# Fusion layer: token mixing, gated linear attention, MLP and quantised gated feed-forward

A Trainium2 kernel in raw Bass, and a series of changes to it. Each change is traced through the code, then its result is given.

The kernel handles 16 batch items as 8 pairs, with two slots per pair, and each engine runs its own instruction stream of hardware loops over the pairs. A first loop computes the mixing, attention and MLP stages and keeps each item in `h2`. After a maximum over all items sets a scale, a second loop normalises and rounds into `zi`, transposes it through PSUM into `xq` and forms the gated product in `hidden`. A second maximum sets the scale for a third loop, which rounds into `hq`, multiplies by `wdT`, adds `h2` and sends the rows out from `outbuf`. Counting semaphores order everything across engines: `j + 1` waits for a slot's new data, and `i * 2` waits until the preceding round has released a buffer.

## The inputs

The reference program's inputs, by name, type and shape:

~~~text
x: float32 [16, 64, 256, 4]
txt: float32 [16, 77, 256]
L0_tok_Wq_w: float32 [64, 64]
L0_tok_Wq_b: float32 [64]
L0_tok_Wk_w: float32 [64, 64]
L0_tok_Wk_b: float32 [64]
L0_tok_Wv_w: float32 [64, 64]
L0_tok_Wv_b: float32 [64]
L0_tok_w_bias: float32 [256, 256]
L0_tok_out_w: float32 [256, 256]
L0_tok_out_b: float32 [256]
L0_tok_ln_g: float32 [256]
L0_tok_ln_b: float32 [256]
L0_tok_local_mask: bool [256, 256]
L0_attn_ln1_w: float32 [256]
L0_attn_ln1_b: float32 [256]
L0_attn_Wq: float32 [256, 256]
L0_attn_Wk: float32 [256, 256]
L0_attn_Wv: float32 [256, 256]
L0_attn_Wg: float32 [256, 256]
L0_attn_Wgk1: float32 [256, 16]
L0_attn_Wgk2: float32 [16, 256]
L0_attn_bgk2: float32 [256]
L0_attn_rms_w: float32 [64]
L0_attn_Wo: float32 [256, 256]
L0_attn_ln2_w: float32 [256]
L0_attn_ln2_b: float32 [256]
L0_attn_W1: float32 [256, 768]
L0_attn_b1: float32 [768]
L0_attn_W2: float32 [768, 256]
L0_attn_b2: float32 [256]
L0_ffn_clip_x: float32 [1]
L0_ffn_clip_down: float32 [1]
L0_ffn_w_gate: float32 [704, 256]
L0_ffn_w_up: float32 [704, 256]
L0_ffn_w_down: float32 [256, 704]
~~~

## The kernel

This version passes the check below. Parts that the changes do not touch are left out, as marked.

~~~python
import concourse.bass as bass
from concourse import mybir
from contextlib import ExitStack
F32 = mybir.dt.float32
BF16 = mybir.dt.bfloat16
U8 = mybir.dt.uint8
ALU = mybir.AluOpType
ACT = mybir.ActivationFunctionType
AX = mybir.AxisListType
P = 128
B = 16
C = 64
L = 256
H = 4
TXT = 77
T = L + TXT
TP = 3 * P
D = H * C
KC = D // P
TILES = 3
TILE = [(0, P), (P, P), (2 * P, TXT)]
MID = [a + n // 2 for a, n in TILE]
HID = 3 * D
MC = HID // P
FF = 704
FC = FF // P
FH = FF - FC * P
NU = 2 * FC + 1
GLN = 16.0
QMAX = 127.0
MAGIC = 1.5 * 2.0 ** 23
EPS = 1e-5
PAIRS = B // 2
SLOTS = (0, 1)
def fusion_layer(nc, A, out):
    ctx = ExitStack()
    with ctx:
        def sb(name, shape, dt=F32):
            return ctx.enter_context(nc.sbuf_tensor(name, shape, dt))
        def sem(name):
            return ctx.enter_context(nc.semaphore(name))
        ident = sb("ident", [P, P])
        causal = sb("causal", [P, P])
        headblk = sb("headblk", [P, P])
        headmean = sb("headmean", [P, P])
        ones = sb("ones", [P, P])
        epsc = sb("epsc", [P, 1])
        cols = sb("cols", [P, 6, KC])
        b1c = sb("b1c", [P, MC])
        wgT = sb("wgT", [P, KC, FF], BF16)
        wuT = sb("wuT", [P, KC, FF], BF16)
        wdT = sb("wdT", [P, FC + 1, D], BF16)
        identb = sb("identb", [P, P], BF16)
        gsc = sb("gsc", [P, 3, FC + 1])
        ginv = sb("ginv", [P, 3 * (FC + 1)])
        sdrow = sb("sdrow", [P, D])
        clips = sb("clips", [P, 2])
        sigc = sb("sigc", [P, 2])
        sc = sb("sc", [P, 6])
        c12 = sb("c12", [P, 2, FC + 1])
        poolc = sb("poolc", [P, 2 * TILES])
        n_w = 8 * KC * D + KC * HID + MC * D
        wts = sb("wts", [P, n_w])
        taken = [0]
        def weight(k, n):
            a = wts[:, taken[0]:taken[0] + k * n].rearrange("p (k n) -> p k n", k=k)
            taken[0] += k * n
            return a
        Wq, Wk, Wv, Wg, Wo, Wgk, out_w = [weight(KC, D) for _ in range(7)]
        ew = weight(2, L)
        W1 = weight(KC, HID)
        W2 = weight(MC, D)
        h2 = sb("h2", [P, B, TILES, D])
        mv2 = sb("mv2", [P, B, TILES, 2])
        r2 = sb("r2", [P, B, TILES])
        za = sb("za", [P, B * TILES])
        zb = sb("zb", [P, B * TILES])
        zmax = sb("zmax", [P, B])
        hmax = sb("hmax", [P, PAIRS])
        hid_n = PAIRS * NU * T
        arena = sb("arena", [P, hid_n])
        used = [0]
        def work(shape, at=None):
            n = 1
            for k in shape[1:]:
                n *= k
            if at is None:
                at = used[0]
                used[0] += n
            a = arena[:shape[0], at:at + n]
            if len(shape) == 3:
# ... lines 92 to 146 left out
        assert used[0] <= hid_n, used[0]
        hidden = arena[:].rearrange("p (r u t) -> p r u t", r=PAIRS, u=NU)
        late = [0]
        def later(k, n, dt=F32):
            words = (k * n * (2 if dt == BF16 else 4) + 3) // 4
            a = wts[:, late[0]:late[0] + words]
            late[0] += words
            assert late[0] <= n_w, late[0]
            return (a if dt == F32 else a.bitcast(dt)).rearrange("p (a b) -> p a b", a=k)
# ... lines 156 to 164 left out
        PS = [ctx.enter_context(nc.psum_tensor(f"bank{b}", [P, 512], F32)) for b in range(8)]
        names = """const_ready w_ready wraw_ready kv_done ek_ready eq_ready ekv_ready nd_done
# ... lines 167 to 174 left out
            prep_pe prep_dve prep_act prep_pool
            zmax_ready zscale_ready zab_ready zy_ready zr_ready zi_ready zt_done xq_ready gu_done
            silu_ready hidn_ready hmax_ready sh_ready hy_ready hi_ready hq_ready dn_done ot_ready of_ready
            amax_ready""".split()
        S = {n: sem(n) for n in names}
        x_ready = [sem(f"x_ready{s}") for s in SLOTS]
        txt_ready = [sem(f"txt_ready{s}") for s in SLOTS]
        out_done = [sem(f"out_done{s}") for s in SLOTS]
        class Sems:
            pass
        E = Sems()
# ... lines 186 to 188 left out
        N_CONST = 22
        PREP_DVE = 9
        PREP_PE = 6
# ... lines 192 to 203 left out
        def _(sp):
            def const(dst, src):
                sp.dma_start(dst, src).then_inc(E.const_ready, 16)
            const(raw_g[:, 0:FC, :], A["w_gate"][0:FC * P, :].rearrange("(a p) b -> p a b", p=P))
            const(raw_g[0:FH, FC, :], A["w_gate"][FC * P:FF, :])
            const(raw_g[FH:P, FC, :], A["w_gate"][FC * P:FF, :])
            const(raw_u[:, 0:FC, :], A["w_up"][0:FC * P, :].rearrange("(a p) b -> p a b", p=P))
            const(raw_u[0:FH, FC, :], A["w_up"][FC * P:FF, :])
            const(raw_u[FH:P, FC, :], A["w_up"][FC * P:FF, :])
            const(raw_d, A["w_down"].rearrange("(a p) b -> p a b", p=P))
            const(raw_m.rearrange("p (a b) -> p a b", a=2), A["w_biasT"].rearrange("(a p) b -> p a b", p=P))
            const(raw_mask, A["maskT"].rearrange("(a p) b -> p a b", p=P))
            const(raw_k1, A["Wgk1T"])
            const(raw_k2, A["Wgk2"])
            const(ident[:], A["ident"])
            const(headblk[:], A["headblk"])
            const(causal[:], A["causal"])
            const(clips[:], A["clips"])
            const(w_kv, A["w_kv"])
            const(w_q, A["w_q"])
            const(w_res, A["w_res"])
            const(ln_g, A["ln_g"].partition_broadcast(P))
            const(ln_b, A["ln_b"].partition_broadcast(P))
            const(b2row, A["b2"].partition_broadcast(P))
            const(cols[:], A["cols"])
            for dst, n in ((Wq, "Wq"), (Wk, "Wk"), (Wv, "Wv"), (Wg, "Wg"), (Wo, "Wo"), (out_w, "out_w"),
                           (W1, "W1"), (W2, "W2")):
                sp.dma_start(dst, A[n].rearrange("(k p) n -> p k n", p=P)).then_inc(E.w_ready, 16)
            sp.dma_start(b1c[:], A["b1"]).then_inc(E.w_ready, 16)
            sp.wait_ge(E.prep_dve, PREP_DVE)
            for s in SLOTS:
                sp.dma_start(slots[s].x[0:C, :], A["x"][s * C:(s + 1) * C, :]).then_inc(x_ready[s], 16)
                sp.dma_start(slots[s].h1[0:TXT, 2, :], A["txt"][s * TXT:(s + 1) * TXT, :]).then_inc(txt_ready[s], 16)
            with sp.Fori(0, PAIRS - 1) as i:
                for s in SLOTS:
                    j = i * 2 + s
                    sp.wait_ge(E.h0_done, j + 1)
                    sp.dma_start(slots[s].x[0:C, :], A["x"][bass.ds((j + 2) * C, C), :]).then_inc(x_ready[s], 16)
                for s in SLOTS:
                    j = i * 2 + s
                    sp.wait_ge(E.slot_free, j + 3)
                    sp.dma_start(slots[s].h1[0:TXT, 2, :],
                                 A["txt"][bass.ds((j + 2) * TXT, TXT), :]).then_inc(txt_ready[s], 16)
            with sp.Fori(0, PAIRS) as i:
                for b in SLOTS:
                    j = i * 2 + b
                    sp.wait_ge(E.of_ready, j + 1)
                    ob = outbuf[b]
                    sp.dma_start(out[bass.ds(j * T, L), :].rearrange("(t p) f -> p t f", p=P),
                                 ob[:, 0:2, :]).then_inc(out_done[b], 16)
                    sp.dma_start(out[bass.ds(j * T + L, TXT), :], ob[0:TXT, 2, :]).then_inc(out_done[b], 16)
            for b in SLOTS:
                sp.wait_ge(out_done[b], 32 * PAIRS)
        @block.tensor
        def _(pe):
            mm = nc.tensor.matmul
            pe.wait_ge(E.const_ready, 16 * N_CONST)
            for m in range(KC):
                last = mm(PS[0][:, m * D:(m + 1) * D], raw_k1[:, m * P:(m + 1) * P], raw_k2, start=True, stop=True)
            last.then_inc(E.prep_pe, 1)
            pe.wait_ge(E.prep_dve, 6)
            for n, src in enumerate((qb, qu)):
                ps = PS[2 + 2 * n:4 + 2 * n]
                for kc in range(KC):
                    o = ps[kc][:, 0:FF // 2].bitcast(BF16)
                    for a in range(FC + 1):
                        rows = P if a < FC else FH
                        last = nc.tensor.transpose(o[:, a * P:a * P + rows], src[0:rows, a, kc * P:(kc + 1) * P],
                                                   identb[0:rows, 0:rows])
                last.then_inc(E.prep_pe, 1)
            for a in range(FC + 1):
                rows = P if a < FC else FH
                o = PS[6 + a // 3][0:rows, (a % 3) * P:(a % 3 + 1) * P].bitcast(BF16)
                for k in range(2):
                    last = nc.tensor.transpose(o[:, k * P:(k + 1) * P], qd[:, k, a * P:a * P + rows], identb[:])
            last.then_inc(E.prep_pe, 1)
            o = PS[1][FH:P, 0:P].bitcast(BF16)
            for k in range(2):
                last = nc.tensor.transpose(o[:, k * P:(k + 1) * P], qd[:, k, FC * P:FF], identb[:])
            last.then_inc(E.prep_pe, 1)
            pe.wait_ge(E.prep_act, 3)
            for k in range(2):
                last = mm(PS[0][:, k * P:(k + 1) * P], ones[:], dg[:, k, :], start=True, stop=True)
# ... lines 287 to 291 left out
            with pe.Fori(0, PAIRS) as i:
                J = [i * 2 + s for s in SLOTS]
# ... lines 294 to 325 left out
                for s in SLOTS:
                    w, j, bk = slots[s], J[s], PS[4 * s:4 * s + 4]
                    pe.wait_ge(E.u_ready, j + 1)
                    for c in range(KC):
                        for t, (t0, n) in enumerate(TILE):
                            last = nc.tensor.transpose(bk[2 * c][:, t0:t0 + n], w.u[0:n, t, c * P:(c + 1) * P],
                                                       ident[0:n, 0:n])
# ... lines 333 to 426 left out
                for s in SLOTS:
                    w, j, bk = slots[s], J[s], PS[4 * s:4 * s + 4]
                    pe.wait_ge(E.u2_ready, j + 1)
                    for c in range(KC):
                        for t, (t0, n) in enumerate(TILE):
                            last = nc.tensor.transpose(bk[1 + 2 * c][:, t0:t0 + n], w.u2[0:n, t, c * P:(c + 1) * P],
                                                       ident[0:n, 0:n])
                    last.then_inc(E.u2t_done, 1)
                for g in range(MC // 2):
                    for s in SLOTS:
                        w, j, bk = slots[s], J[s], PS[4 * s:4 * s + 4]
                        if g == 0:
                            pe.wait_ge(E.xn2a_ready, j + 1)
                            pe.wait_ge(E.xn2v_ready, j + 1)
                        if g == 2:
                            pe.wait_ge(E.hl_ready, i * 2 * MC + s * 2 + 2)
                        for m in (2 * g, 2 * g + 1):
                            for k in range(KC):
                                last = mm(bk[(0, 2, 1, 3, 0, 2)[m]][:, 0:T], W1[:, k, m * P:(m + 1) * P],
                                          w.xn2[:, k, 0:T], start=(k == 0), stop=(k == KC - 1))
                            last.then_inc(E.w1_done, 1)
                for s in SLOTS:
                    w, j, bk = slots[s], J[s], PS[4 * s:4 * s + 4]
                    pe.wait_ge(E.hid_ready, i * MC + 2 * (MC // 2 - 1) + s + 1)
                    for t, (t0, n) in enumerate(TILE):
                        for k in range(MC):
                            last = mm(bk[1 + 2 * (t // 2)][0:n, (t % 2) * D:(t % 2 + 1) * D], w.hid[:, k, t0:t0 + n],
                                      W2[:, k, :], start=(k == 0), stop=(k == MC - 1))
                    last.then_inc(E.w2_done, 1)
            with pe.Fori(0, PAIRS) as i:
                for b in SLOTS:
                    j = i * 2 + b
                    pe.wait_ge(E.zi_ready, j + 1)
                    pe.wait_ge(E.xq_ready, i * 2)
                    o = PS[6 + b][:].bitcast(BF16).rearrange("p (k t) -> p k t", k=2)
                    for c in range(KC):
                        for t in range(TILES):
                            last = nc.tensor.transpose(o[:, c, t * P:(t + 1) * P], zi[b][:, t, c * P:(c + 1) * P],
                                                       identb[:])
                    last.then_inc(E.zt_done, 1)
                pe.wait_ge(E.xq_ready, i * 2 + 2)
                for u in range(NU):
                    n = i * NU + u
                    pe.wait_ge(E.hidn_ready, n + (u < 2))
                    gb, ub = PS[2 * (u % 3)], PS[2 * (u % 3) + 1]
                    for w_, bank in ((wgT, gb), (wuT, ub)):
                        for b in ((0, 1) if u == NU - 1 else (u // FC,)):
                            a = FC if u == NU - 1 else u % FC
                            rows = slice(FH * b, FH * b + FH) if u == NU - 1 else slice(0, P)
                            for k in range(KC):
                                last = mm(bank[rows, 0:T], w_[:, k, a * P:min(FF, (a + 1) * P)], xq[b][:, k, 0:T],
                                          start=(k == 0), stop=(k == KC - 1))
                    last.then_inc(E.gu_done, 1)
            with pe.Fori(0, PAIRS) as i:
                pe.wait_ge(E.hq_ready, i + 1)
                for b in SLOTS:
                    j = i * 2 + b
                    pe.wait_ge(E.ot_ready, i * 2)
                    for t, (t0, n) in enumerate(TILE):
                        o = PS[2 * b + t // 2][0:n, (t % 2) * D:(t % 2 + 1) * D]
                        for a in range(FC):
                            mm(o, hq[:, b * FC + a, t0:t0 + n], wdT[:, a, :], start=(a == 0), stop=False)
                        rows = slice(FH * b, FH * b + FH)
                        last = mm(o, hq[rows, NU - 1, t0:t0 + n], wdT[rows, FC, :], start=False, stop=True)
                    last.then_inc(E.dn_done, 1)
        @block.scalar
        def _(act):
            a_ = nc.scalar.activation
            act.wait_ge(E.const_ready, 16 * N_CONST)
            act.wait_ge(E.prep_dve, 1)
            a_(ew.rearrange("p a b -> p (a b)"), raw_m, ACT.Exp).then_inc(E.prep_act, 1)
            a_(sigc[:], clips[:], ACT.Exp, scale=-1.0).then_inc(E.prep_act, 1)
            act.wait_ge(E.prep_pe, 1)
            nc.scalar.copy(Wgk.rearrange("p a b -> p (a b)"), PS[0][:]).then_inc(E.prep_act, 1)
            nc.scalar.mul(headmean[:], headblk[:], 1.0 / C).then_inc(E.prep_act, 1)
            act.wait_ge(E.prep_dve, PREP_DVE)
            act.wait_ge(E.prep_pool, 1)
            act.wait_ge(E.prep_pe, PREP_PE)
            act.wait_ge(E.w_ready, 16 * 9)
            with act.Fori(0, PAIRS) as i:
                J = [i * 2 + s for s in SLOTS]
                for s in SLOTS:
                    w, j, bk = slots[s], J[s], PS[4 * s:4 * s + 4]
                    act.wait_ge(E.kv_done, j + 1)
                    for t in range(2):
                        last = a_(w.ek[:, t, :].rearrange("p (h d) -> p h d", h=H),
                                  bk[t][:].rearrange("p (h e d) -> p h e d", h=H, e=2)[:, :, 0, :], ACT.Exp)
                    last.then_inc(E.ek_ready, 1)
# ... lines 515 to 564 left out
                    a_(w.sq, w.sq, ACT.Exp).then_inc(E.X_ready, 1)
                for s in SLOTS:
                    w, j, bk = slots[s], J[s], PS[4 * s:4 * s + 4]
                    act.wait_ge(E.u2t_done, j + 1)
                    a_(w.xn2[:, 0, 0:T], bk[1][:, 0:T], ACT.Identity, bias=cols[:, 5, 0:1],
                       scale=cols[:, 4, 0:1]).then_inc(E.xn2a_ready, 1)
                for g in range(MC // 2):
                    for s in SLOTS:
                        w, j, bk = slots[s], J[s], PS[4 * s:4 * s + 4]
                        for m in (2 * g, 2 * g + 1):
                            act.wait_ge(E.w1_done, i * 2 * MC + (2 * g + s) * 2 + m % 2 + 1)
                            a_(w.hid[:, m, 0:T], bk[(0, 2, 1, 3, 0, 2)[m]][:, 0:T], ACT.Identity,
                               bias=b1c[:, m:m + 1]).then_inc(E.hl_ready, 1)
                    for s in SLOTS if g else ():
                        w = slots[s]
                        act.wait_ge(E.lk_ready, i * MC + 2 * (g - 1) + s + 1)
                        hh = w.hid[:, 2 * g - 2:2 * g, :]
                        a_(hh, hh, ACT.Square).then_inc(E.hid_ready, 1)
                for s in SLOTS:
                    w = slots[s]
                    act.wait_ge(E.lk_ready, i * MC + MC - 2 + s + 1)
                    a_(w.hid[:, MC - 2:MC, :], w.hid[:, MC - 2:MC, :], ACT.Square).then_inc(E.hid_ready, 1)
                for s in SLOTS:
                    w, j = slots[s], J[s]
                    act.wait_ge(E.h2_ready, j + 1)
                    nc.scalar.copy(h2[:, j, :, :], w.x1).then_inc(E.h2_kept, 1)
            with act.Fori(0, PAIRS) as i:
                for b in SLOTS:
                    j = i * 2 + b
                    act.wait_ge(E.zab_ready, 1)
                    act.wait_ge(E.zr_ready, i * 2)
                    for t in range(TILES):
                        last = a_(zy[b][:, t, :], h2[:, j, t, :], ACT.Identity, bias=zb[:, bass.ds(j * TILES + t, 1)],
                                  scale=za[:, bass.ds(j * TILES + t, 1)])
                    last.then_inc(E.zy_ready, 1)
                for b in SLOTS:
                    j = i * 2 + b
                    act.wait_ge(E.zt_done, j + 1)
                    o = PS[6 + b][:].bitcast(BF16).rearrange("p (k t) -> p k t", k=2)
                    nc.scalar.copy(xq[b][:, :, 0:T], o[:, :, 0:T]).then_inc(E.xq_ready, 1)
                for u in range(NU):
                    n = i * NU + u
                    act.wait_ge(E.gu_done, n + 1)
                    act.wait_ge(E.hidn_ready, n + (u < 2))
                    a = FC if u == NU - 1 else u % FC
                    a_(sg[u % 3], PS[2 * (u % 3)][:, 0:T], ACT.Silu, scale=c12[:, 0, a:a + 1]).then_inc(E.silu_ready, 1)
            with act.Fori(0, PAIRS) as i:
                act.wait_ge(E.sh_ready, 1)
                a_(hidden[:, i, :, :], hidden[:, i, :, :], ACT.Copy, scale=sc[:, 5:6], bias=MAGIC).then_inc(E.hy_ready, 1)
        @block.vector
        def _(dve):
            v = nc.vector
            ts_, stt, tt = v.tensor_scalar, v.scalar_tensor_tensor, v.tensor_tensor
            v.memset(ones[:], 1.0)
            v.memset(epsc[:], EPS)
            dve.wait_ge(E.const_ready, 16 * N_CONST)
            tt(raw_m, raw_m, raw_mask.rearrange("p a b -> p (a b)"), ALU.mult).then_inc(E.prep_dve, 1)
            for n, src in enumerate((raw_g, raw_u)):
                last = v.tensor_reduce(gsc[:, n, :], src, AX.X, ALU.max, apply_absolute_value=True)
            v.memset(gsc[:, 2, :], 1.0).then_inc(E.prep_dve, 1)
            dve.wait_ge(E.prep_dve, 2)
            v.tensor_reduce(gsc[:, 2, 0:2], raw_d, AX.X, ALU.max, apply_absolute_value=True).then_inc(E.prep_dve, 1)
            dve.wait_ge(E.prep_dve, 3)
            g2 = gsc[:].rearrange("p a b -> p (a b)")
            v.reciprocal(ginv[:], g2)
            v.tensor_copy(identb[:], ident[:]).then_inc(E.prep_dve, 1)
            dve.wait_ge(E.prep_dve, 4)
            for n, src in enumerate((raw_g, raw_u, raw_d)):
                for a in range(FC + 1 if n < 2 else 2):
                    ts_(src[:, a, :], src[:, a, :], ginv[:, n * (FC + 1) + a:n * (FC + 1) + a + 1], QMAX, ALU.mult, ALU.mult)
# ... lines 635 to 645 left out
            dve.wait_ge(E.prep_pe, 3)
            for n, dst in enumerate((wgT, wuT)):
                for kc in range(KC):
                    v.tensor_copy(dst[:, kc, :], PS[2 + 2 * n + kc][:, 0:FF // 2].bitcast(BF16))
# ... lines 650 to 666 left out
            def stats(w, sem_st, sem_mv, sem_pw, j, srcs, twice=False):
                n = len(srcs)
                for t, src in enumerate(srcs):
                    last = v.bn_stats(w.st[:, t, :], src)
                last.then_inc(sem_st, 1)
# ... lines 672 to 682 left out
            with dve.Fori(0, PAIRS) as i:
                J = [i * 2 + s for s in SLOTS]
# ... lines 685 to 729 left out
                for s in SLOTS:
# ... lines 731 to 742 left out
                    for (t0, n), mid in zip(TILE, MID):
                        tt(w.ga[:, :, t0:t0 + n], w.gp[:, :, t0:t0 + n],
                           w.gp[:, :, mid:mid + 1].to_broadcast([P, KC, n]), ALU.subtract)
                    for n, (a, b) in enumerate(((0, 1), (0, 2), (1, 2))):
                        last = tt(w.cd[:, :, n:n + 1], w.gp[:, :, MID[a]:MID[a] + 1], w.gp[:, :, MID[b]:MID[b] + 1],
                                  ALU.subtract)
# ... lines 749 to 769 left out
                for s in SLOTS:
# ... lines 771 to 779 left out
                    tt(w.S[:, 1, :, :], w.S[:, 1, :, :], w.S[:, 2, :, :], ALU.add).then_inc(E.S2_ready, 1)
                for c, (t0, n) in enumerate(TILE):
                    for s in SLOTS:
                        w, j, bk = slots[s], J[s], PS[4 * s:4 * s + 4]
# ... lines 784 to 835 left out
                    stats(w, E.st3_ready, E.mv3_ready, E.pw3_ready, j, [w.x1[:, t, :] for t in range(TILES)])
                for s in SLOTS:
                    w, j, bk = slots[s], J[s], PS[4 * s:4 * s + 4]
                    dve.wait_ge(E.r3_ready, j + 1)
                    for t in range(TILES):
                        n = TILE[t][1]
                        last = ts_(w.h1[0:n, t, :], w.x1[0:n, t, :], w.mv[0:n, t, 0:1], w.rs[0:n, 0, t:t + 1],
                                   ALU.subtract, ALU.mult)
                    v.tensor_copy(mv2[:, j, :, :], w.mv)
                    v.tensor_copy(r2[:, j, :], w.rs[:, 0, :]).then_inc(E.z_ready, 1)
                    dve.wait_ge(E.z_ready, j + 1)
                    v.tensor_reduce(zmax[:, bass.ds(j, 1)], w.h1.rearrange("p a b -> p (a b)"), AX.X, ALU.max,
                                    apply_absolute_value=True).then_inc(E.slot_free, 1)
            dve.wait_ge(E.slot_free, B + 2)
            v.tensor_reduce(sc[:, 0:1], zmax[:], AX.X, ALU.max).then_inc(E.zmax_ready, 1)
            dve.wait_ge(E.amax_ready, 1)
            tt(sc[:, 2:3], sc[:, 1:2], sigc[:, 0:1], ALU.mult).then_inc(E.zscale_ready, 1)
            dve.wait_ge(E.zscale_ready, 1)
            v.reciprocal(sc[:, 3:4], sc[:, 2:3])
            for n in range(2):
                last = ts_(c12[:, n, :], gsc[:, n, :], sc[:, 2:3], None, ALU.mult)
            last.then_inc(E.zscale_ready, 1)
            dve.wait_ge(E.zscale_ready, 2)
            ts_(za[:], r2[:].rearrange("p a b -> p (a b)"), sc[:, 3:4], None, ALU.mult).then_inc(E.zscale_ready, 1)
            dve.wait_ge(E.zscale_ready, 3)
            stt(zb[:], mv2[:].rearrange("p a b c -> p (a b) c")[:, :, 0], -1.0, za[:], ALU.mult, ALU.mult).then_inc(E.zab_ready, 1)
            with dve.Fori(0, PAIRS) as i:
                for b in SLOTS:
                    j = i * 2 + b
                    dve.wait_ge(E.zy_ready, j + 1)
                    dve.wait_ge(E.zt_done, i * 2)
                    ts_(zi[b], zy[b], MAGIC, MAGIC, ALU.add, ALU.subtract).then_inc(E.zr_ready, 1)
                    dve.wait_ge(E.zr_ready, j + 1)
                    ts_(zi[b], zi[b], QMAX, -QMAX - 1.0, ALU.min, ALU.max).then_inc(E.zi_ready, 1)
                for u in range(NU):
                    a = FC if u == NU - 1 else u % FC
                    dve.wait_ge(E.silu_ready, i * NU + u + 1)
                    stt(hidden[:, i, u, :], PS[2 * (u % 3) + 1][:, 0:T], c12[:, 1, a:a + 1], sg[u % 3],
                        ALU.mult, ALU.mult).then_inc(E.hidn_ready, 1)
                dve.wait_ge(E.hidn_ready, i * NU + NU + 2)
                v.tensor_reduce(hmax[:, bass.ds(i, 1)], hidden[:, i, :, :].rearrange("p u t -> p (u t)"), AX.X,
                                ALU.max, apply_absolute_value=True).then_inc(E.hmax_ready, 1)
            dve.wait_ge(E.hmax_ready, PAIRS)
            v.tensor_reduce(sc[:, 0:1], hmax[:], AX.X, ALU.max).then_inc(E.zmax_ready, 1)
            dve.wait_ge(E.amax_ready, 2)
            tt(sc[:, 4:5], sc[:, 1:2], sigc[:, 1:2], ALU.mult).then_inc(E.zscale_ready, 1)
            dve.wait_ge(E.zscale_ready, 4)
            v.reciprocal(sc[:, 5:6], sc[:, 4:5])
            ts_(sdrow[:], sdrow[:], sc[:, 4:5], None, ALU.mult).then_inc(E.sh_ready, 1)
            with dve.Fori(0, PAIRS) as i:
                dve.wait_ge(E.hy_ready, i + 1)
                dve.wait_ge(E.dn_done, i * 2)
                ts_(hq, hidden[:, i, :, :], MAGIC, QMAX, ALU.subtract, ALU.min).then_inc(E.hi_ready, 1)
                dve.wait_ge(E.hi_ready, i + 1)
                ts_(hq, hq, -QMAX - 1.0, None, ALU.max).then_inc(E.hq_ready, 1)
                for b in SLOTS:
                    j = i * 2 + b
                    dve.wait_ge(E.dn_done, j + 1)
                    dve.wait_ge(E.of_ready, i * 2)
                    dve.wait_ge(E.sh_ready, 1)
                    tt(otmp[b][:, 0:2, :], PS[2 * b][:].rearrange("p (a b) -> p a b", a=2), sdrow[:].unsqueeze(1).to_broadcast([P, 2, D]), ALU.mult)
                    tt(otmp[b][0:TXT, 2, :], PS[2 * b + 1][0:TXT, 0:D], sdrow[0:TXT, :], ALU.mult).then_inc(E.ot_ready, 1)
        @block.gpsimd
        def _(pool):
            g = nc.gpsimd
            g.memset(poolc[:], -0.5).then_inc(E.prep_pool, 1)
            pool.wait_ge(E.prep_pool, 1)
            pool.wait_ge(E.prep_dve, PREP_DVE)
            pool.wait_ge(E.const_ready, 16 * N_CONST)
            def rsqrt(w, n, sem_pw, sem_r, j):
                pool.wait_ge(sem_pw, j + 1)
                g.tensor_tensor(w.rs[:, 0, 0:n], w.pw[:, 0, 0:n], poolc[:, 0:n], ALU.pow).then_inc(sem_r, 1)
            with pool.Fori(0, PAIRS) as i:
                J = [i * 2 + s for s in SLOTS]
                for s in SLOTS:
                    rsqrt(slots[s], 2, E.pw0_ready, E.r0_ready, J[s])
                for s in SLOTS:
                    w, j = slots[s], J[s]
                    pool.wait_ge(E.hn_ready, j + 1)
                    g.tensor_tensor(w.hn, w.hn, ln_g.unsqueeze(1).to_broadcast([P, 2, D]), ALU.mult).then_inc(E.hg_ready, 1)
                    pool.wait_ge(E.hg_ready, j + 1)
                    g.tensor_tensor(w.h1[:, 0:2, :], w.hn, ln_b.unsqueeze(1).to_broadcast([P, 2, D]),
                                    ALU.add).then_inc(E.h1_ready, 1)
                for s in SLOTS:
                    w, j = slots[s], J[s]
                    pool.wait_ge(E.pw1_ready, j + 1)
                    g.tensor_tensor(w.rs.rearrange("p a b -> p (a b)"), w.pw.rearrange("p a b -> p (a b)"),
                                    poolc[:, 0:2 * TILES], ALU.pow).then_inc(E.r1_ready, 1)
                    pool.wait_ge(E.r1_ready, j + 1)
                    g.tensor_tensor(w.inv, w.rs[:, 1, :], w.pw[:, 0, :], ALU.mult).then_inc(E.hg2_ready, 1)
                    pool.wait_ge(E.hg2_ready, j + 1)
                    g.tensor_tensor(w.inv, w.inv, w.rs[:, 0, :], ALU.mult).then_inc(E.inv_ready, 1)
                for s in SLOTS:
                    w, j = slots[s], J[s]
                    pool.wait_ge(E.X_ready, j + 1)
                    pool.wait_ge(E.gw_ready, j + 1)
                    g.tensor_tensor(w.sq, w.sq, w.gw, ALU.mult).then_inc(E.xg_ready, 1)
                for s in SLOTS:
                    rsqrt(slots[s], TILES, E.pw2_ready, E.r2_ready, J[s])
                for s in SLOTS:
                    w, j = slots[s], J[s]
                    pool.wait_ge(E.u2_ready, j + 1)
                    g.tensor_tensor(w.x1, w.x1, w.h1, ALU.add).then_inc(E.xb_ready, 1)
                    pool.wait_ge(E.xb_ready, j + 1)
                    g.tensor_tensor(w.x1, w.x1, b2row.unsqueeze(1).to_broadcast([P, TILES, D]),
                                    ALU.add).then_inc(E.xh_ready, 1)
                for s in SLOTS:
                    rsqrt(slots[s], TILES, E.pw3_ready, E.r3_ready, J[s])
            for n in range(2):
                pool.wait_ge(E.zmax_ready, n + 1)
                g.partition_all_reduce(sc[:, 1:2], sc[:, 0:1], P, bass.bass_isa.ReduceOp.max).then_inc(E.amax_ready, 1)
            with pool.Fori(0, PAIRS) as i:
                for b in SLOTS:
                    j = i * 2 + b
                    pool.wait_ge(E.ot_ready, j + 1)
                    pool.wait_ge(out_done[b], i * 32)
                    g.tensor_tensor(outbuf[b][:, 0:2, :], otmp[b][:, 0:2, :], h2[:, j, 0:2, :], ALU.add)
                    g.tensor_tensor(outbuf[b][0:TXT, 2, :], otmp[b][0:TXT, 2, :], h2[0:TXT, j, 2, :],
                                    ALU.add).then_inc(E.of_ready, 1)
def kernel(**inputs):
    import numpy as np
    import concourse.bacc as bacc
    from concourse import mybir as mb
    from concourse.bass_utils import run_bass_kernel_spmd as run
    a = {k: np.asarray(v) for k, v in inputs.items()}
    tok = {k[7:]: v for k, v in a.items() if k.startswith("L0_tok_")}
    att = {k[8:]: v for k, v in a.items() if k.startswith("L0_attn_")}
    ffn = {k[7:]: v for k, v in a.items() if k.startswith("L0_ffn_")}
    def column(v):
        return v.reshape(-1, P).T
    eye = np.eye(P, dtype=np.float32)
    arrays = {
        "x": a["x"].reshape(B * C, L * H),
        "txt": a["txt"].reshape(B * TXT, D),
        "w_gate": ffn["w_gate"], "w_up": ffn["w_up"], "w_down": ffn["w_down"],
        "w_biasT": tok["w_bias"].T, "maskT": tok["local_mask"].T,
        "Wgk1T": att["Wgk1"].T, "Wgk2": att["Wgk2"],
        "ident": eye,
        "headblk": np.kron(np.eye(2, dtype=np.float32), np.ones((C, C), np.float32)),
        "causal": np.triu(np.ones((P, P), np.float32)),
        "clips": np.broadcast_to(np.concatenate([ffn["clip_x"], ffn["clip_down"]]), (P, 2)),
        "w_kv": np.concatenate([np.concatenate([tok["Wk_w"].T, tok["Wv_w"].T], axis=1),
                                np.concatenate([tok["Wk_b"], tok["Wv_b"]])[None]], axis=0),
        "w_q": np.concatenate([tok["Wq_w"].T, tok["Wq_b"][None]], axis=0),
        "w_res": np.concatenate([np.broadcast_to(np.eye(C, dtype=np.float32)[:, None], (C, H, C)),
                                 tok["out_b"].reshape(1, H, C)], axis=0),
# ... lines 982 to 989 left out
    for name, v in arrays.items():
        v = np.ascontiguousarray(v)
        feeds[f"in_{name}"] = v
        aps[name] = nc.dram_tensor(f"in_{name}", v.shape, mb.dt.from_np(v.dtype), kind="ExternalInput").ap()
    out = nc.dram_tensor("out_0", (B * T, D), mb.dt.float32, kind="ExternalOutput").ap()
# ... lines 995 to 998 left out
~~~

## The check

Each version is built for the chip and then run in the instruction-level simulator with its race detector on. The run must end, and the outputs must be finite and agree with the reference within bounds. A version can fail by a data race (a PSUM bank conflict among them), a semaphore race, a deadlock, NaN or inf, wrong values, a read of memory that it has not written, or a refusal by the build. The simulator fills memory that was never written with NaN and refuses most reads of bytes that still belong to an earlier tile.

## Change 1, to the kernel above

~~~diff
--- before.py
+++ after.py
@@ -58,6 +58,7 @@
         sigc = sb("sigc", [P, 2])
         sc = sb("sc", [P, 6])
         c12 = sb("c12", [P, 2, FC + 1])
+        poolz = sb("poolz", [P, 8])
         poolc = sb("poolc", [P, 2 * TILES])
         n_w = 8 * KC * D + KC * HID + MC * D
         wts = sb("wts", [P, n_w])
@@ -247,13 +248,13 @@
             with sp.Fori(0, PAIRS) as i:
                 for b in SLOTS:
                     j = i * 2 + b
-                    sp.wait_ge(E.of_ready, j + 1)
+                    sp.wait_ge(E.of_ready, j + 3)
                     ob = outbuf[b]
                     sp.dma_start(out[bass.ds(j * T, L), :].rearrange("(t p) f -> p t f", p=P),
                                  ob[:, 0:2, :]).then_inc(out_done[b], 16)
                     sp.dma_start(out[bass.ds(j * T + L, TXT), :], ob[0:TXT, 2, :]).then_inc(out_done[b], 16)
             for b in SLOTS:
-                sp.wait_ge(out_done[b], 32 * PAIRS)
+                sp.wait_ge(out_done[b], 32 * PAIRS + 32)
         @block.tensor
         def _(pe):
             mm = nc.tensor.matmul
@@ -457,14 +458,14 @@
                 for b in SLOTS:
                     j = i * 2 + b
                     pe.wait_ge(E.zi_ready, j + 1)
-                    pe.wait_ge(E.xq_ready, i * 2)
+                    pe.wait_ge(E.xq_ready, i * 2 + 2)
                     o = PS[6 + b][:].bitcast(BF16).rearrange("p (k t) -> p k t", k=2)
                     for c in range(KC):
                         for t in range(TILES):
                             last = nc.tensor.transpose(o[:, c, t * P:(t + 1) * P], zi[b][:, t, c * P:(c + 1) * P],
                                                        identb[:])
                     last.then_inc(E.zt_done, 1)
-                pe.wait_ge(E.xq_ready, i * 2 + 2)
+                pe.wait_ge(E.xq_ready, i * 2 + 4)
                 for u in range(NU):
                     n = i * NU + u
                     pe.wait_ge(E.hidn_ready, n + (u < 2))
@@ -481,7 +482,7 @@
                 pe.wait_ge(E.hq_ready, i + 1)
                 for b in SLOTS:
                     j = i * 2 + b
-                    pe.wait_ge(E.ot_ready, i * 2)
+                    pe.wait_ge(E.ot_ready, i * 2 + 2)
                     for t, (t0, n) in enumerate(TILE):
                         o = PS[2 * b + t // 2][0:n, (t % 2) * D:(t % 2 + 1) * D]
                         for a in range(FC):
@@ -592,14 +593,14 @@
                 for b in SLOTS:
                     j = i * 2 + b
                     act.wait_ge(E.zab_ready, 1)
-                    act.wait_ge(E.zr_ready, i * 2)
+                    act.wait_ge(E.zr_ready, i * 2 + 2)
                     for t in range(TILES):
                         last = a_(zy[b][:, t, :], h2[:, j, t, :], ACT.Identity, bias=zb[:, bass.ds(j * TILES + t, 1)],
                                   scale=za[:, bass.ds(j * TILES + t, 1)])
                     last.then_inc(E.zy_ready, 1)
                 for b in SLOTS:
                     j = i * 2 + b
-                    act.wait_ge(E.zt_done, j + 1)
+                    act.wait_ge(E.zt_done, j + 3)
                     o = PS[6 + b][:].bitcast(BF16).rearrange("p (k t) -> p k t", k=2)
                     nc.scalar.copy(xq[b][:, :, 0:T], o[:, :, 0:T]).then_inc(E.xq_ready, 1)
                 for u in range(NU):
@@ -863,9 +864,9 @@
                 for b in SLOTS:
                     j = i * 2 + b
                     dve.wait_ge(E.zy_ready, j + 1)
-                    dve.wait_ge(E.zt_done, i * 2)
+                    dve.wait_ge(E.zt_done, i * 2 + 2)
                     ts_(zi[b], zy[b], MAGIC, MAGIC, ALU.add, ALU.subtract).then_inc(E.zr_ready, 1)
-                    dve.wait_ge(E.zr_ready, j + 1)
+                    dve.wait_ge(E.zr_ready, j + 3)
                     ts_(zi[b], zi[b], QMAX, -QMAX - 1.0, ALU.min, ALU.max).then_inc(E.zi_ready, 1)
                 for u in range(NU):
                     a = FC if u == NU - 1 else u % FC
@@ -884,14 +885,14 @@
             ts_(sdrow[:], sdrow[:], sc[:, 4:5], None, ALU.mult).then_inc(E.sh_ready, 1)
             with dve.Fori(0, PAIRS) as i:
                 dve.wait_ge(E.hy_ready, i + 1)
-                dve.wait_ge(E.dn_done, i * 2)
+                dve.wait_ge(E.dn_done, i * 2 + 2)
                 ts_(hq, hidden[:, i, :, :], MAGIC, QMAX, ALU.subtract, ALU.min).then_inc(E.hi_ready, 1)
                 dve.wait_ge(E.hi_ready, i + 1)
                 ts_(hq, hq, -QMAX - 1.0, None, ALU.max).then_inc(E.hq_ready, 1)
                 for b in SLOTS:
                     j = i * 2 + b
-                    dve.wait_ge(E.dn_done, j + 1)
-                    dve.wait_ge(E.of_ready, i * 2)
+                    dve.wait_ge(E.dn_done, j + 3)
+                    dve.wait_ge(E.of_ready, i * 2 + 2)
                     dve.wait_ge(E.sh_ready, 1)
                     tt(otmp[b][:, 0:2, :], PS[2 * b][:].rearrange("p (a b) -> p a b", a=2), sdrow[:].unsqueeze(1).to_broadcast([P, 2, D]), ALU.mult)
                     tt(otmp[b][0:TXT, 2, :], PS[2 * b + 1][0:TXT, 0:D], sdrow[0:TXT, :], ALU.mult).then_inc(E.ot_ready, 1)
@@ -899,6 +900,10 @@
         def _(pool):
             g = nc.gpsimd
             g.memset(poolc[:], -0.5).then_inc(E.prep_pool, 1)
+            for n, start in enumerate((E.zr_ready, E.zt_done, E.xq_ready, E.ot_ready, E.dn_done, E.of_ready)):
+                g.memset(poolz[:, n:n + 1], 0.0).then_inc(start, 2)
+            for b, start in enumerate(out_done):
+                g.memset(poolz[:, 6 + b:7 + b], 0.0).then_inc(start, 32)
             pool.wait_ge(E.prep_pool, 1)
             pool.wait_ge(E.prep_dve, PREP_DVE)
             pool.wait_ge(E.const_ready, 16 * N_CONST)
@@ -947,8 +952,8 @@
             with pool.Fori(0, PAIRS) as i:
                 for b in SLOTS:
                     j = i * 2 + b
-                    pool.wait_ge(E.ot_ready, j + 1)
-                    pool.wait_ge(out_done[b], i * 32)
+                    pool.wait_ge(E.ot_ready, j + 3)
+                    pool.wait_ge(out_done[b], i * 32 + 32)
                     g.tensor_tensor(outbuf[b][:, 0:2, :], otmp[b][:, 0:2, :], h2[:, j, 0:2, :], ALU.add)
                     g.tensor_tensor(outbuf[b][0:TXT, 2, :], otmp[b][0:TXT, 2, :], h2[0:TXT, j, 2, :],
                                     ALU.add).then_inc(E.of_ready, 1)
~~~

The change adds a `poolz` tile whose eight GpSimd memsets raise `zr_ready`, `zt_done`, `xq_ready`, `ot_ready`, `dn_done` and `of_ready` by 2 and each `out_done` by 32, and raises waits on these semaphores by the same amounts. Two things are to be checked: whether every wait on these eight semaphores counts its start increment, and whether `out_done[b]` may take increments from both GpSimd and the output DMAs.

GpSimd issues the eight memsets before its first wait, each into its own column of the new `poolz`. Six semaphores gain 2. In the loops that use them, each has two waits: `xq_ready` at `i * 2 + 2` and `i * 2 + 4`, and `zr_ready`, `zt_done`, `ot_ready`, `dn_done` and `of_ready` at `i * 2 + 2` and `j + 3`. Every threshold is its old value plus 2, so each still counts the same producer increments. The largest `j + 3` is 18, which is 2 plus 16 producer increments, so the last round is reached.

`out_done[b]` gains 32 from its memset and 2 × 16 per round from SP's two DMAs, giving 288 after 8 rounds, exactly `32 * PAIRS + 32`. GpSimd passes `pool.wait_ge(out_done[b], i * 32 + 32)` before the adds that raise `of_ready`, and SP's DMAs wait for `of_ready`. The memset's 32 therefore lands before any DMA adds to it, and no later round's DMA can fill an earlier count. The Trainium skill's DMA page says that a DMA's semaphore must be 0 at its first DMA use. The change departs from that rule; the counts still hold, since the offset is fixed and has landed first, and every threshold counts whole rounds.

Verdict: it passes the check.

Result: the version passed the check.

## Change 2, on top of change 1

~~~diff
--- before.py
+++ after.py
@@ -482,7 +482,7 @@
                 pe.wait_ge(E.hq_ready, i + 1)
                 for b in SLOTS:
                     j = i * 2 + b
-                    pe.wait_ge(E.ot_ready, i * 2 + 2)
+                    pe.wait_ge(E.ot_ready, i * 2)
                     for t, (t0, n) in enumerate(TILE):
                         o = PS[2 * b + t // 2][0:n, (t % 2) * D:(t % 2 + 1) * D]
                         for a in range(FC):
@@ -593,7 +593,7 @@
                 for b in SLOTS:
                     j = i * 2 + b
                     act.wait_ge(E.zab_ready, 1)
-                    act.wait_ge(E.zr_ready, i * 2 + 2)
+                    act.wait_ge(E.zr_ready, i * 2)
                     for t in range(TILES):
                         last = a_(zy[b][:, t, :], h2[:, j, t, :], ACT.Identity, bias=zb[:, bass.ds(j * TILES + t, 1)],
                                   scale=za[:, bass.ds(j * TILES + t, 1)])
~~~

The change lowers TensorE's wait on `ot_ready` and ScalarE's wait on `zr_ready` from `i * 2 + 2` to `i * 2`, leaving the start increments in place. Two things are to be checked: whether TensorE's down-projection writes to `PS` stay ordered after VectorE's reads from the preceding round, and whether ScalarE's writes to `zy[b]` stay ordered after VectorE's reads from the preceding round.

`ot_ready` starts at 2 and VectorE adds 2 per round, so `i * 2` now covers only rounds through i − 2. TensorE has already passed `pe.wait_ge(E.hq_ready, i + 1)`, though. VectorE raises `hq_ready` with its second `ts_` on `hq`, after waiting on `hi_ready` for the first. Both follow, in VectorE's queue, the `tt` reads of `PS[2 * b]` and `PS[2 * b + 1]` from round i − 1. The Trainium skill calls this queue strict FIFO, and its VectorE page draws an op's last input as consumed before the next op issues; it lets an op that is not held start before the pipe is empty, but here the first `ts_` has also completed, by `hi_ready`, before the second one issues. Those reads are over before the matmuls of round i write the banks. At i = 0 no such reads exist.

`zr_ready` likewise covers only rounds through i − 2. In round i − 1 ScalarE passed `act.wait_ge(E.zt_done, j + 3)` with j = 2i − 1: 2i + 2, which is the start 2 plus 2i TensorE increments. Those transposes waited for `zi_ready` at 2i, and VectorE raised that only after `dve.wait_ge(E.zr_ready, j + 3)` confirmed its op reading `zy[b]`. Both reads are complete before ScalarE writes `zy[b]` again.

Verdict: it passes the check.

Result: the version passed the check.

## Change 3, to the kernel above

~~~diff
--- before.py
+++ after.py
@@ -599,7 +599,7 @@
                     last.then_inc(E.zy_ready, 1)
                 for b in SLOTS:
                     j = i * 2 + b
-                    act.wait_ge(E.zt_done, j + 1)
+                    act.wait_ge(E.zt_done, j + 3)
                     o = PS[6 + b][:].bitcast(BF16).rearrange("p (k t) -> p k t", k=2)
                     nc.scalar.copy(xq[b][:, :, 0:T], o[:, :, 0:T]).then_inc(E.xq_ready, 1)
                 for u in range(NU):
~~~

The change raises ScalarE's wait on `zt_done` before the copy into `xq[b]` from `j + 1` to `j + 3`. Two things are to be checked: whether TensorE can issue the `zt_done` increments that each wait counts without first needing the `xq_ready` increment behind it, and whether the total of `zt_done` increments reaches the threshold of the last round.

At i = 0 VectorE rounds both slots, and `zi_ready` reaches 2. TensorE passes `pe.wait_ge(E.zi_ready, j + 1)` for b = 0 and b = 1, with `pe.wait_ge(E.xq_ready, i * 2)` at 0, and each slot's transposes add 1 to `zt_done`. That makes 2. TensorE then stands at `pe.wait_ge(E.xq_ready, i * 2 + 2)`, needing 2, before its gate and up matmuls and before the transposes of round 1.

`xq_ready` comes from ScalarE's `nc.scalar.copy(xq[b][:, :, 0:T], o[:, :, 0:T]).then_inc(E.xq_ready, 1)`. For b = 0 that copy now waits for `zt_done` at 3, with 2 present. The third increment belongs to round 1 of TensorE, behind the `xq_ready` wait; the two `xq_ready` increments are behind ScalarE's wait. Neither engine can move.

The total fails as well: TensorE adds 2 in each of 8 rounds, 16 in all, while j = 15 asks for 18. That shortage belongs to the last round, so the circle in round 0 stops the kernel first, as a deadlock between ScalarE and TensorE.

Verdict: it deadlocks.

Result: the version deadlocked.

~~~text
DeadlockException: Deadlock detected!
simulate(): machine quiescent with 7 timeline(s) still parked — deadlock:
  Core 0: ACT waits for PE, PE waits for ACT.
  The program has branches, so an instruction said to be still to come may never run.
  Core 0: ACT is stuck at I-1071 (TensorCopy, kernel.py:604): zt_done (Sem201) is 2 and must be >= 3. PE I-628 (Matmult, kernel.py:464) adds 1 on each pass of its loop, and PE is stuck in that loop at I-1924; 1 more instruction would add to it.
  Core 0: PE is stuck at I-1924 (FusedRegOps, just before kernel.py:477): xq_ready (Sem202) is 0 and must be >= 2. ACT I-1071 (TensorCopy, kernel.py:604) would add 1, but ACT is stuck at it; 1 more instruction would add to it.
[cut]
~~~
